# A change to a kernel

A Trainium2 kernel in raw Bass. Each change is traced through the code before it is run; then its result is given, and at the end why.

## The inputs

From the reference program:

~~~python
kernel_name = 'mk_sandwich_d1_jaxref_r4_5d108b'
~~~

The reference program's inputs, by name, type and shape:

~~~text
L0_attn_x: float32 [8, 2048, 256]
L0_attn_time_decay: float32 [256]
L0_attn_time_first: float32 [256]
L0_attn_time_mix_k: float32 [1, 1, 256]
L0_attn_time_mix_v: float32 [1, 1, 256]
L0_attn_time_mix_r: float32 [1, 1, 256]
L0_attn_Wk: float32 [256, 256]
L0_attn_Wv: float32 [256, 256]
L0_attn_Wr: float32 [256, 256]
L0_attn_Wo: float32 [256, 256]
L0_ffn_router_w: float32 [256, 8]
L0_ffn_w1: float32 [8, 256, 256]
L0_ffn_w2: float32 [8, 256, 256]
L0_ffn_shared_gate_up: float32 [256, 512]
L0_ffn_shared_down: float32 [256, 256]
L0_ffn_shared_gate_w: float32 [256, 1]
~~~

## The kernel

This version passes the check below. Parts that the changes do not touch are left out, as marked.

~~~python
from contextlib import ExitStack
import concourse.bass as bass
from concourse import mybir
ALU = mybir.AluOpType
ACT = mybir.ActivationFunctionType
AX_X = mybir.AxisListType.X
F32 = mybir.dt.float32
F32R = mybir.dt.float32r
BF16 = mybir.dt.bfloat16
U32 = mybir.dt.uint32
I32 = mybir.dt.int32
P = 128
TC = 512
# ... lines 14 to 16 left out
CARRY = 4
BLK = 256
XW = 272
def rwkv_moe(nc, x, decay, u_in, mix_k, mix_v, mix_r, wkT, wvT, wrT, woT, router, w1, w2,
             gate_up, down, gate_w, out):
    B, T, D = x.shape
    E = w1.shape[0]
    H = D // P
    N = B * T
    NCH = N // TC
    assert D == 256 and E == 8 and T == CARRY * TC
    RW = E + 2
    CAP = N + BLK
    C_W, C_POS, C_TOK, C_EXT = D, D + 2, D + 3, D + 4
    NEXT = XW - C_EXT
    SKIP = 2.0
    NF = N // BLK
    NB1 = NF + E - 1
    NB = 2 * NB1
    NBP = NB1 + 1
    NX, NYB = 16, 12
    LY = 2
    LTS = (6, 9)
    ROWS_HELD = max(LTS) + 1
    NPR = 4
    NPAIR = (NB1 + 1) // 2
    NJ = N // BLK
    x_v = x.rearrange("b (c j p) d -> (b c) p j d", j=NT, p=P)
    out_r = out.rearrange("b t d -> (b t) d")
    d_xd = [nc.dram_tensor(f"d_xd{s}", [E * CAP + BLK, XW], F32).ap() for s in range(2)]
    d_xs = nc.dram_tensor("d_xs", [E * CAP + BLK, D], F32).ap()
    d_ys = nc.dram_tensor("d_ys", [E * CAP + BLK, D], F32).ap()
    with ExitStack() as ctx:
        def sb(name, shape, dt=F32):
            return ctx.enter_context(nc.sbuf_tensor(name, shape, dt))
        def sem(name):
            return ctx.enter_context(nc.semaphore(name))
# ... lines 54 to 80 left out
        ee = sb("ee", [P, H, TC + 1])
# ... lines 82 to 85 left out
        h2n = sb("h2n", [P, NT, XW])
# ... lines 87 to 96 left out
        iotac = sb("iotac", [P, E])
# ... lines 98 to 111 left out
        idx = sb("idx", [P, NT, 8], U32)
# ... lines 113 to 119 left out
        tb = sb("tb", [P, 2, E])
        sgt = sb("sgt", [P, NT])
        posa = sb("posa", [P, 2 * NT])
        ixs = sb("ixs", [P, 2, 2 * NT], U32)
        toki = sb("toki", [P, NT], I32)
        tok = sb("tok", [P, NT])
        ext = sb("ext", [P, 2, NT, NEXT])
        sqw = sb("sqw", [P, NPR, 4])
        varw = sb("varw", [P, NPR, 4])
        rsw = sb("rsw", [P, NPR, 4])
        mh4 = sb("mh4", [P, 4])
        cnt = sb("cnt", [P, 2, E])
        nbk = sb("nbk", [P, 2, E])
        cum = sb("cum", [P, 2, E])
        wstep = sb("wstep", [P, 2, E])
# ... lines 135 to 141 stand in the diff
        PS = [ctx.enter_context(nc.psum_tensor(f"PS{i}", [P, TC], F32)) for i in range(8)]
        pK = [PS[1], PS[0]]
        pV = [PS[1], PS[0]]
        pR = [PS[6], PS[4]]
        pO = [PS[6], PS[5]]
        pG = [PS[7], PS[1]]
        pU = [PS[0], PS[3]]
        pT1 = [PS[2], PS[3]]
        pRK = PS[4]
# ... lines 151 to 170 left out
        s_const = sem("s_const")
# ... lines 172 to 221 left out
        s_rkh = sem("s_rkh")
        s_rkl = sem("s_rkl")
# ... lines 224 to 234 left out
        s_sg = sem("s_sg")
        s_rk = sem("s_rk")
        s_gt = sem("s_gt")
        s_up = sem("s_up")
        s_hs = sem("s_hs")
        s_mul = sem("s_mul")
        s_shh = sem("s_shh")
        s_shl = sem("s_shl")
        s_dn = sem("s_dn")
        s_ys = sem("s_ys")
        s_scy = sem("s_scy")
        s_sct = [sem(f"s_sct{k}") for k in range(2)]
        s_zt = sem("s_zt")
# ... lines 248 to 257 stand in the diff
        s_Tx = sem("s_Tx")
        s_xh = sem("s_xh")
        s_xl = sem("s_xl")
        s_hid = sem("s_hid")
        s_sil = sem("s_sil")
        s_w1h = sem("s_w1h")
        s_w1l = sem("s_w1l")
        s_ah = sem("s_ah")
        s_al2 = sem("s_al2")
# ... lines 267 to 269 left out
        s_sqw = sem("s_sqw")
        s_vaw = sem("s_vaw")
        s_rsw = sem("s_rsw")
        s_back = sem("s_back")
        s_backa = sem("s_backa")
        s_fin = sem("s_fin")
        R_LG, R_TOP, R_EX, R_IDX, R_IDF, R_MM = range(1, 7)
        NRO = 6
        L_POS, L_TB, L_PM, L_POSA, L_IX, L_P2, L_DST = range(1, 8)
# ... lines 279 to 285 stand in the diff
        def rows(t):
            return flat(t).rearrange("p (j d) -> p j d", j=NT)
        xb = [t[:, i * 2 * XW:(i + 1) * 2 * XW].bitcast(F32).rearrange("p (j d) -> p j d", j=2)
# ... lines 289 to 295 stand in the diff
        xk = [flat(t)[:, i * 2 * D:(i + 1) * 2 * D].rearrange("p (j d) -> p j d", j=2) for t in (ysh, xin) for i in range(2)]
        xTh = [hTh[:, 0, 0:TC], rkh[:, 0, :], hTh[:, 1, 0:TC]]
        xTl = [hTl[:, 0, 0:TC], rkl[:, 0, :], hTl[:, 1, 0:TC]]
        aTh = [h2h[:, 0, :], shh[:, 0, :], h2h[:, 1, :]]
        aTl = [h2l[:, 0, :], shl[:, 0, :], h2l[:, 1, :]]
        w1h = [shh[:, 1, :], rkh[:, 1, :], flat(woh)]
        w1l = [shl[:, 1, :], rkl[:, 1, :], flat(wol)]
        stf = st[:, :, :, :].rearrange("p k a t -> p (k a t)")
        tbf = stf[:, NT * XW:NT * XW + 4 * NBP].rearrange("p (k s b) -> p k s b", k=2, s=2)
        h2x = stf[:, 0:NT * XW].rearrange("p (j d) -> p j d", j=NT)
        room = (flat(al), flat(h2n))
        big = [t[:, 0:E * NBP].rearrange("p (b e) -> p b e", e=E) for t in room]
# ... lines 308 to 312 left out
        def landed(w):
            return s_yo[w % NYB], 32 * (w // NYB + 1)
# ... lines 315 to 318 left out
        def _(sp):
# ... lines 320 to 325 left out
            with nc.allow_non_contiguous_dma(reason="small vectors, once"):
                for i, v in enumerate((mix_k, mix_v, mix_r)):
                    sp.dma_start(vec[:, i, :], v.rearrange("o t (a p) -> p (o t a)", p=P)).then_inc(s_vec, 16)
                load_weights(0)
                for i, v in enumerate((u_in, decay)):
                    sp.dma_start(vec[:, 3 + i, :], v.rearrange("(a p) -> p a", p=P)).then_inc(s_vec, 16)
                load_weights(1)
                sp.wait_ge(s_const, NCONST)
                sp.dma_start(rwf[:, :, 0:E], src_mat(router)).then_inc(s_rwf, 16)
# ... lines 335 to 365 stand in the diff
                    if i:
                        sp.wait_ge(s_we, 32 * (i // 2))
                    for k, src in enumerate((w1[i // 2], w2[i // 2])):
                        sp.dma_start(raw[:, k * H * D:(k + 1) * H * D].rearrange("p (a n) -> p a n", a=H), src_mat(src)
                                     ).then_inc(s_we, 16)
                if 0 < i < NCH:
                    sp.wait_ge(s_nx, n(i - 1, NT, NT))
                    sp.dma_start(xin[:, :, :], x_v[i]).then_inc(s_x, 16)
# ... lines 374 to 385 stand in the diff
                s = b // NB1
                r = sp.value_load(tabx[0:1, s, b % NB1:b % NB1 + 1], min_val=0, max_val=E * CAP)
                first_row[b % ROWS_HELD] = r
                sp.dma_start(xb[b % NX], d_xd[s][bass.ds(r, BLK), :].rearrange("(p j) d -> p j d", p=P)
                             ).then_inc(s_xb[b % NX], 16)
            def load_result(w):
                if w >= NYB:
                    sp.wait_ge(*landed(w - NYB))
                rows_in = d_xs if w < NB1 else d_ys
                sp.dma_start(yb[w % NYB], rows_in[bass.ds(first_row[w % ROWS_HELD], BLK), :].rearrange("(p j) d -> p j d", p=P)
# ... lines 396 to 423 stand in the diff
            for w in range(NB - NYB, NB):
                sp.wait_ge(*landed(w))
        @block.gpsimd
        def _(pool):
            g = nc.gpsimd
            g.memset(ident[:, :], 0.0).then_inc(s_const, 1)
            g.memset(lowf[:, :], 1.0).then_inc(s_const, 1)
            pool.wait_ge(s_const, 2)
            g.affine_select(out=ident[:, :], in_=ident[:, :], compare_op=ALU.not_equal, fill=1.0,
                            base=0, pattern=[[-1, P]], channel_multiplier=1).then_inc(s_const, 1)
            g.affine_select(out=lowf[:, :], in_=lowf[:, :], compare_op=ALU.is_gt, fill=0.0,
                            base=0, pattern=[[1, P]], channel_multiplier=-1).then_inc(s_const, 1)
            g.memset(rwf[:, :, :], 0.0).then_inc(s_const, 1)
            g.memset(mhalf[:, :], -0.5).then_inc(s_const, 1)
            g.memset(zero[:, :], 0.0).then_inc(s_const, 1)
            g.memset(mh4[:, :], -0.5).then_inc(s_const, 1)
            g.memset(ext[:, :, :, :], 0.0).then_inc(s_const, 1)
            g.memset(oneb[:, :], 1.0).then_inc(s_const, 1)
            g.memset(ones8[:, :], 1.0).then_inc(s_const, 1)
            g.iota(ioti[:, :], [[1, NBP]], base=0, channel_multiplier=0).then_inc(s_const, 1)
            g.iota(toki[:, :], [[P, NT]], base=0, channel_multiplier=1).then_inc(s_const, 1)
            for e in range(E):
# ... lines 446 to 456 stand in the diff
                g.tensor_scalar(var[:, w, :], mvw[:, :, 1], EPS, None, ALU.add).then_inc(s_va[w], 1)
                g.tensor_scalar(nm, mvw[:, :, 0], -1.0, None, ALU.mult).then_inc(s_va[w], 1)
                pool.wait_ge(s_va[w], n(c, 2, 2))
                g.tensor_tensor(rstd[:, w, :], var[:, w, :], mhalf[:, :], ALU.pow).then_inc(s_rs[w], 1)
                pool.wait_ge(s_rs[w], c + 1)
                g.tensor_tensor(nb[:, w, :], nm, rstd[:, w, :], ALU.mult).then_inc(s_nb[w], 1)
            def scale_in(c):
                if c:
                    pool.wait_ge(s_nx, n(c - 1, NT, NT))
# ... lines 466 to 470 left out
            def scale_o(m):
# ... lines 472 to 474 left out
                g.tensor_scalar(var[:, 1, :], sq[:, 0, :], 1.0 / D, EPS, ALU.mult, ALU.add).then_inc(s_va[1], 1)
                pool.wait_ge(s_va[1], m + 1)
                g.tensor_tensor(rstd[:, 1, :], var[:, 1, :], mhalf[:, :], ALU.pow).then_inc(s_rs[1], 1)
            def scale_h2(m):
# ... lines 479 to 481 left out
                g.tensor_scalar(var[:, 2, :], sq[:, 1, :], 1.0 / D, EPS, ALU.mult, ALU.add).then_inc(s_va[2], 1)
# ... lines 483 to 485 left out
                g.tensor_tensor(nb[:, 2, :], nmx[:, m % 4, :], rstd[:, 2, :], ALU.mult).then_inc(s_nb[2], 1)
                if m >= 2:
                    pool.wait_ge(s_exc, m - 1)
                g.tensor_tensor(ext[:, m % 2, :, 0], var[:, 2, :], rstd[:, 2, :], ALU.mult).then_inc(s_ex, 1)
                g.tensor_scalar(ext[:, m % 2, :, 1], nmx[:, m % 4, :], -1.0, None, ALU.mult).then_inc(s_ex, 1)
            def scatter(m, s):
                if s == 0:
                    pool.wait_ge(s_h2, n(m, NT, NT))
                    pool.wait_ge(s_ex, n(m, 2, 2))
                    g.tensor_copy(h2n_of(m)[:, :, C_EXT:XW], ext[:, m % 2, :, :]).then_inc(s_exc, 1)
# ... lines 496 to 498 left out
                for j in range(NT):
                    k = s * NT + j
                    g.indirect_dma_start(d_xd[s], bass.IndirectOffsetOnAxis(ap=ixs[:, m % 2, k:k + 1], axis=0),
                                         h2n_of(m)[:, j, :], None).then_inc(s_sct[s], 16)
            def shared_scatter(m):
                pool.wait_ge(s_pl, n(m, NPL, L_IX))
                for j in range(NT):
                    pool.wait_ge(s_ys, n(m, NT, j + 1))
                    g.indirect_dma_start(d_xs, bass.IndirectOffsetOnAxis(ap=ixs[:, m % 2, j:j + 1], axis=0),
                                         ysh_of(m)[:, j, :], None).then_inc(s_scy, 16)
            scale_in(0)
            for i in range(NCH + 3):
                if on(i - 4):
                    scale_o(i - 4)
                if on(i - 5):
                    scatter(i - 5, 0)
                    scatter(i - 5, 1)
                if on(i - 4):
                    scale_h2(i - 4)
                if 0 < i < NCH:
# ... lines 519 to 529 stand in the diff
            scatter(NCH - 2, 0)
            scatter(NCH - 1, 0)
            scatter(NCH - 2, 1)
            shared_scatter(NCH - 2)
            shared_scatter(NCH - 1)
            scatter(NCH - 1, 1)
            def rows_at(w, j, col):
                return bass.IndirectOffsetOnAxis(ap=xb[w % NX][:, j, col:col + 1].bitcast(U32), axis=0)
            def sums_out(w):
                pool.wait_ge(s_y, 2 * (w + 1))
                for j in range(2):
                    g.indirect_dma_start(d_ys, rows_at(w, j, C_POS), yb[w % NYB][:, j, :], None,
                                         bounds_check=E * CAP - 1, oob_is_err=False).then_inc(s_yo[w % NYB], 16)
            def last_scale(q):
                many = min(2, NB1 - 2 * q)
                at = slice(0, 2 * many)
                pool.wait_ge(s_sqw, 2 * (2 * q + many))
                if q >= NPR:
                    pool.wait_ge(s_fin, 4 * (q - NPR + 1))
                g.tensor_scalar(varw[:, q % NPR, at], sqw[:, q % NPR, at], 1.0 / D, EPS, ALU.mult, ALU.add).then_inc(s_vaw, 1)
                pool.wait_ge(s_vaw, q + 1)
                g.tensor_tensor(rsw[:, q % NPR, at], varw[:, q % NPR, at], mh4[:, at], ALU.pow).then_inc(s_rsw, 1)
            def tokens_out(v):
                w = NB1 + v
                pool.wait_ge(s_fin, 2 * (v + 1))
                for j in range(2):
                    g.indirect_dma_start(out_r, rows_at(w, j, C_TOK), yb[w % NYB][:, j, :], None,
                                         bounds_check=N - 1, oob_is_err=False).then_inc(s_yo[w % NYB], 16)
            for w in range(NB1):
                sums_out(w)
            for q in range(NPAIR + 1):
                if q < NPAIR:
                    last_scale(q)
                for v in (2 * q - 2, 2 * q - 1):
                    if 0 <= v < NB1:
                        tokens_out(v)
        @block.scalar
        def _(act):
            A = nc.scalar
            copy = A.copy
# ... lines 570 to 627 left out
            def own_exp(i):
                act.wait_ge(s_dl, i + 1)
                first = int(i % CARRY == 0)
                for a in range(H):
                    A.activation(ee[:, a, first:TC], dl[:, a, first:TC], ACT.Exp, bias=vec[:, 3, a:a + 1]
# ... lines 633 to 723 left out
            def rw_high(i):
# ... lines 725 to 727 left out
                copy(rkh[:, :, :], ee[:, :, 0:TC]).then_inc(s_rkh, 1)
            act.wait_ge(s_vec, 16 * 5)
            A.activation(posw[:, :], vec[:, 4, :], ACT.Exp).then_inc(s_aprep, 1)
            act.wait_ge(s_const, NCONST)
# ... lines 732 to 735 left out
            high_mix(2, ee)
# ... lines 737 to 801 left out
            h2_high(z)
            A.preload_act_table(ACT.Silu)
            gate(y)
            A.preload_act_table_set("natural_log_exp_and_others")
            gate_weight(z)
            routed_exps(z)
            shared_high(y)
            A.preload_act_table(ACT.Silu)
            gate(z)
# ... lines 811 to 817 stand in the diff
                    act.wait_ge(s_vaw, q - NPR + 1)
                act.wait_ge(s_y, 2 * (w + 1))
                for j in range(2):
                    if 2 * v + j >= 2:
                        act.wait_ge(s_sqw, 2 * v + j - 1)
                    A.activation(sqo[:, 0, j, :], yb[w % NYB][:, j, :], ACT.Square,
                                 accum_out=sqw[:, q % NPR, 2 * k + j:2 * k + j + 1]).then_inc(s_sqw, 1)
            def back_second(v):
                w = NB1 + v
                act.wait_ge(s_xb[w % NX], 16 * (w // NX + 1))
                if v >= 4:
                    act.wait_ge(s_fin, 2 * (v - 3))
                A.activation(xk[v % 4][:, 1, :], xb[w % NX][:, 1, 0:D], ACT.Identity, bias=xb[w % NX][:, 1, C_EXT + 1:C_EXT + 2],
                             scale=xb[w % NX][:, 1, C_EXT:C_EXT + 1]).then_inc(s_backa, 1)
# ... lines 832 to 838 stand in the diff
                    copy(xTh[t % 3], PS[t % 2][:, :]).then_inc(s_xh, 1)
                    base = act.value_load(tabp[0:1, t // NB1, t % NB1:t % NB1 + 1], min_val=0, max_val=(E - 1) * 1024)
                    copy(w1h[t % 3], weh[:, bass.ds(base, H * D)]).then_inc(s_w1h, 1)
                u = t - 3
                if 0 <= u < NB:
                    act.wait_ge(s_hid, u + 1)
                    if u >= 3:
                        act.wait_ge(s_al2, u - 2)
                    A.activation(sil[u % 3], hidB[u % 3][:, :], ACT.Silu).then_inc(s_sil, 1)
# ... lines 848 to 851 left out
                if t - 7 >= NB1:
                    last_squares(t - 7 - NB1)
                    back_second(t - 7 - NB1)
        @block.vector
        def _(dve):
            V = nc.vector
            temp = (al, be, ee)
            def mix(i):
                dve.wait_ge(s_wld[i // 2], 32)
                src = flat(stage[i // 2])[:, (i % 2) * H * D:(i % 2 + 1) * H * D]
                for s in range(2):
                    for a in range(H):
                        m = vec[:, i, a:a + 1] if s == 0 else omm[:, i, a:a + 1]
                        V.tensor_scalar(flat(temp[i])[:, (s * H + a) * D:(s * H + a + 1) * D],
                                        src[:, a * D:(a + 1) * D], m, None, ALU.mult).then_inc(s_tmp, 1)
            def low_part(lo, src, hi):
                V.tensor_tensor(lo, src, hi.bitcast(F32), ALU.subtract).then_inc(s_wl, 1)
            def all_of(t):
                return t[:, :, :].rearrange("p a n -> p (a n)")
            def centred(k, rows_of):
                if k:
                    dve.wait_ge(s_cen, NCN * k)
                V.tensor_reduce(wom[:, :], rows_of, AX_X, ALU.add).then_inc(s_cen, 1)
                dve.wait_ge(s_cen, n(k, NCN, 1))
                V.tensor_scalar(wom[:, :], wom[:, :], 1.0 / D, None, ALU.mult).then_inc(s_cen, 1)
                dve.wait_ge(s_cen, n(k, NCN, 2))
                for a in range(H):
                    V.tensor_scalar(rows_of[:, a, :], rows_of[:, a, :], wom[:, a:a + 1], None, ALU.subtract
# ... lines 880 to 909 left out
            def running_max(i):
                if i:
                    dve.wait_ge(s_rkl, i)
                    dve.wait_ge(s_den, i)
                    dve.wait_ge(s_num, i)
                if i % CARRY == 0:
                    V.memset(ee[:, :, 0:1], -1e30).then_inc(s_cy, 1)
                    V.memset(st[:, :, :, 0:1], 0.0).then_inc(s_cy, 1)
                else:
                    dve.wait_ge(s_pc, i)
                    V.tensor_copy(ee[:, :, 0], pc[:, :]).then_inc(s_cy, 1)
                    V.tensor_copy(st[:, :, :, 0:1], st[:, :, :, TC:TC + 1]).then_inc(s_cy, 1)
                dve.wait_ge(s_cy, n(i, 2, 2))
                for a in range(H):
                    dve.wait_ge(s_k, n(i, 2, a + 1))
                    V.tensor_tensor_scan(ee[:, a, 1:TC + 1], negw[:, a:a + 1].to_broadcast([P, TC]),
                                         kk[:, a, :], ee[:, a, 0:1], ALU.add, ALU.max).then_inc(s_pm, 1)
            def step_up(i):
# ... lines 928 to 930 left out
                V.tensor_copy(pc[:, :], ee[:, :, TC]).then_inc(s_pc, 1)
                V.tensor_tensor(dl[:, :, :], kk[:, :, :], ee[:, :, 0:TC], ALU.subtract).then_inc(s_dl, 1)
            def residual(m):
# ... lines 934 to 936 left out
                for j in range(NT):
                    V.scalar_tensor_tensor(out=x1[:, j, :], in0=o_tile(j), scalar=rstd[:, 1, j:j + 1],
                                           in1=x1[:, j, :], op0=ALU.mult, op1=ALU.add).then_inc(s_x1, 1)
            def sums(i):
                dve.wait_ge(s_be, i + 1)
                dve.wait_ge(s_al, i + 1)
                for a in range(H):
                    V.tensor_tensor_scan(st[:, 0, a, 1:TC + 1], al[:, a, :], be[:, a, :], st[:, 0, a, 0:1],
                                         ALU.mult, ALU.add).then_inc(s_scb, 1)
            def weighed(i):
                dve.wait_ge(s_be, i + 1)
                dve.wait_ge(s_v, n(i, 2, 2))
                V.tensor_tensor(kk[:, :, :], be[:, :, :], vv[:, :, :], ALU.mult).then_inc(s_bv, 1)
            def weighed_sums(i):
                dve.wait_ge(s_al, i + 1)
                dve.wait_ge(s_bv, i + 1)
                for a in range(H):
                    V.tensor_tensor_scan(st[:, 1, a, 1:TC + 1], al[:, a, :], kk[:, a, :], st[:, 1, a, 0:1],
                                         ALU.mult, ALU.add).then_inc(s_scn, 1)
            def denominator(i):
                dve.wait_ge(s_E, n(i, 2, 2))
                if i % CARRY == 0:
                    V.memset(ee[:, :, 0:1], 1.0).then_inc(s_e0, 1)
# ... lines 960 to 962 left out
                V.scalar_tensor_tensor(out=be[:, :, :], in0=ee[:, :, 0:TC], scalar=EBOUND, in1=st[:, 0, :, 0:TC],
                                       op0=ALU.min, op1=ALU.add).then_inc(s_den, 1)
            def own_value(i):
# ... lines 966 to 970 left out
                V.scalar_tensor_tensor(out=dl[:, :, :], in0=ee[:, :, 0:TC], scalar=EBOUND, in1=vv[:, :, :],
                                       op0=ALU.min, op1=ALU.mult).then_inc(s_ev, 1)
            def numerator(i):
                dve.wait_ge(s_ev, i + 1)
                dve.wait_ge(s_scn, n(i, 2, 2))
                V.tensor_tensor(dl[:, :, :], dl[:, :, :], st[:, 1, :, 0:TC], ALU.add).then_inc(s_num, 1)
            def turned_low(c):
# ... lines 978 to 986 left out
                for a in range(H):
                    dve.wait_ge(s_hh, n(c, 3, a + 2))
                    V.tensor_tensor(hTl[:, a, 1:TC + 1], pT1[a][:, :], hTh[:, a, 1:TC + 1].bitcast(F32),
                                    ALU.subtract).then_inc(s_hl, 1)
            def h2_low(m):
                for a in range(H):
                    dve.wait_ge(s_h2h, n(m, 2, a + 1))
                    V.tensor_tensor(h2l_of(m)[:, a, :], pT2_of(m)[a][:, :], h2h_of(m)[:, a, :].bitcast(F32), ALU.subtract
                                    ).then_inc(s_h2l, 1)
            def route(m):
# ... lines 997 to 1004 left out
                V.tensor_reduce(lg[:, :, :], parts.rearrange("p j s e -> p j e s"), AX_X, ALU.add).then_inc(s_ro, 1)
                dve.wait_ge(s_ro, n(m, NRO, R_LG))
                for j in range(NT):
                    last = V.max(top[:, j, :], lg[:, j, 0:E])
                last.then_inc(s_ro, 1)
                dve.wait_ge(s_ro, n(m, NRO, R_TOP))
                V.tensor_tensor(ex[:, :, :], top[:, :, :], top[:, :, 0:1].to_broadcast([P, NT, E]), ALU.subtract
                                ).then_inc(s_ro, 1)
                for j in range(NT):
                    last = V.max_index(idx[:, j, :], top[:, j, :], lg[:, j, 0:E])
                last.then_inc(s_ro, 1)
# ... lines 1016 to 1018 left out
                experts = iota8[:, :].unsqueeze(1).to_broadcast([P, NT, E])
                V.tensor_tensor(mm[:, 0, :, :], experts, idf[:, :, 0:1].to_broadcast([P, NT, E]), ALU.is_equal)
                V.tensor_tensor(mm[:, 1, :, :], experts, idf[:, :, 1:2].to_broadcast([P, NT, E]), ALU.is_equal
                                ).then_inc(s_ro, 1)
            def place(m):
                dve.wait_ge(s_rk, m + 1)
                V.tensor_tensor(pos[:, :, :, :], pRK[:, 0:2 * NT * E].rearrange("p (s j e) -> p s j e", s=2, j=NT),
                                tb[:, :, :].unsqueeze(2).to_broadcast([P, 2, NT, E]), ALU.add).then_inc(s_pl, 1)
                dve.wait_ge(s_pl, n(m, NPL, L_POS))
                V.tensor_tensor(tb[:, :, :], tb[:, :, :],
                                pRK[:, 2 * NT * E:2 * (NT + 1) * E].rearrange("p (s e) -> p s e", s=2), ALU.add
                                ).then_inc(s_pl, 1)
                V.tensor_tensor(pm[:, :, :, :], mm[:, :, :, :], pos[:, :, :, :], ALU.mult).then_inc(s_pl, 1)
                dve.wait_ge(s_pl, n(m, NPL, L_PM))
                V.tensor_reduce(posa[:, :], pm[:, :, :, :].rearrange("p s j e -> p (s j) e"), AX_X, ALU.add
# ... lines 1034 to 1046 left out
                V.tensor_copy(h2n_of(m)[:, :, C_POS].bitcast(U32), posa[:, NT:2 * NT]).then_inc(s_pl, 1)
                V.tensor_scalar(h2n_of(m)[:, :, C_TOK].bitcast(U32), tok[:, :], float(m * TC), None, ALU.add).then_inc(s_pl, 1)
            def weights(m):
# ... lines 1050 to 1053 left out
                V.tensor_reduce(ssum[:, m % 2, 0, :], pw[:, :, :], AX_X, ALU.add).then_inc(s_wt, 1)
                V.tensor_scalar(ssum[:, m % 2, 1, :], sgt[:, :], 1.0, None, ALU.add).then_inc(s_wt, 1)
# ... lines 1056 to 1061 left out
                V.tensor_tensor(h2n_of(m)[:, :, C_W:C_W + 2], pw[:, :, 0:2], ssum[:, m % 2, 0, :].unsqueeze(2).to_broadcast([P, NT, 2]),
                                ALU.mult).then_inc(s_wt, 1)
            def gated(i):
                dve.wait_ge(s_num, i + 1)
                dve.wait_ge(s_tr, n(i, 2, 2))
                V.scalar_tensor_tensor(out=dl[:, :, :], in0=tr[:, :, :], scalar=1.0, in1=dl[:, :, :],
                                       op0=ALU.add, op1=ALU.mult).then_inc(s_q, 1)
            def receptance(i):
                dve.wait_ge(s_r0, i + 1)
                dve.wait_ge(s_q, i + 1)
                V.tensor_tensor(ee[:, :, 0:TC], be[:, :, :], dl[:, :, :], ALU.mult).then_inc(s_rw, 1)
            def receptance_low(i):
                dve.wait_ge(s_rkh, i + 1)
                if i:
                    dve.wait_ge(s_O, n(i - 1, 2, 2))
                V.tensor_tensor(rkl[:, :, :], ee[:, :, 0:TC], rkh[:, :, :].bitcast(F32), ALU.subtract).then_inc(s_rkl, 1)
            def shared(m):
                for f in range(H):
                    dve.wait_ge(s_hs, n(m, 2, f + 1))
                    dve.wait_ge(s_up, n(m, 2, f + 1))
                    V.tensor_tensor(hf[:, f, :], hf[:, f, :], pU[f][:, :], ALU.mult).then_inc(s_mul, 1)
            def shared_low(m):
# ... lines 1084 to 1086 left out
                for f in range(H):
                    V.tensor_tensor(shl[:, f, :], hf[:, f, :], shh[:, f, :].bitcast(F32), ALU.subtract
# ... lines 1089 to 1091 left out
            V.tensor_scalar(omm[:, :, :], vec[:, 0:3, :], -1.0, 1.0, ALU.mult, ALU.add).then_inc(s_prep, 1)
            dve.wait_ge(s_aprep, 1)
            V.tensor_scalar(negw[:, :], posw[:, :], -1.0, None, ALU.mult).then_inc(s_prep, 1)
# ... lines 1095 to 1103 left out
            V.tensor_reduce(wom[:, :], wo_in, AX_X, ALU.add).then_inc(s_prep, 1)
            dve.wait_ge(s_prep, 3)
            V.tensor_scalar(wom[:, :], wom[:, :], 1.0 / D, None, ALU.mult).then_inc(s_prep, 1)
            dve.wait_ge(s_prep, 4)
            for a in range(H):
                V.tensor_scalar(x1[:, a, :], wo_in[:, a, :], wom[:, a:a + 1], 0.5, ALU.subtract, ALU.mult
                                ).then_inc(s_tmp, 1)
            dve.wait_ge(s_wld[3], 16)
            dve.wait_ge(s_tmp, 14)
            centred(0, flat(dl)[:, 0:H * D].rearrange("p (a n) -> p a n", a=H))
            dve.wait_ge(s_const, NCONST)
            V.tensor_copy(iotb[:, :], ioti[:, :]).then_inc(s_prep, 1)
            V.tensor_copy(tok[:, :], toki[:, :]).then_inc(s_prep, 1)
            V.tensor_scalar(iot2[:, :], ioti[:, :], float(BLK), None, ALU.mult).then_inc(s_tb0, 1)
            dve.wait_ge(s_wh, 4)
            low_part(all_of(wol), x1[:, 0:2, :].rearrange("p j d -> p (j d)"), all_of(woh))
            dve.wait_ge(s_wh, 5)
            low_part(all_of(wgl), flat(tr), all_of(wgh))
            dve.wait_ge(s_wh, 6)
            low_part(all_of(wdl), flat(dl)[:, 0:H * D], all_of(wdh))
            dve.wait_ge(s_aprep, 3)
            V.tensor_tensor(rwp[:, :, RW:2 * RW], rwf[:, :, :], rwp[:, :, 0:RW].bitcast(F32), ALU.subtract
                            ).then_inc(s_prep, 1)
            dve.wait_ge(s_prep, 7)
# ... lines 1128 to 1134 stand in the diff
                    route(i - 5)
                if on(i - 3):
                    step_up(i - 3)
                if i % 2 and 1 <= i // 2 <= E:
                    expert_centred(i // 2 - 1)
                if on(i - 5):
                    place(i - 5)
                    weights(i - 5)
                if on(i - 4):
                    residual(i - 4)
# ... lines 1145 to 1194 left out
            place(z)
            counted()
            weights(z)
            shared_low(y)
            def blocks_of(h):
                V.tensor_tensor(bigj[h], cnt[:, h, :].unsqueeze(2).to_broadcast([P, E, NJ]),
                                iot2[:, 0:NJ].unsqueeze(1).to_broadcast([P, E, NJ]), ALU.is_gt).then_inc(s_tb, 1)
                dve.wait_ge(s_tb, n(h, NTB, 2))
                V.tensor_reduce(nbk[:, h, :], bigj[h], AX_X, ALU.add).then_inc(s_tb, 1)
# ... lines 1204 to 1228 stand in the diff
            dve.wait_ge(s_tb0, 1)
            blocks_of(0)
            ends_of(0)
            experts_of(0)
# ... lines 1233 to 1239 stand in the diff
                col = C_W + w // NB1
                for j in range(2):
                    t = yb[w % NYB][:, j, :]
                    V.scalar_tensor_tensor(out=t, in0=outB[w % 3][:, j * D:(j + 1) * D], scalar=xb[w % NX][:, j, col:col + 1],
                                           in1=t, op0=ALU.mult, op1=ALU.add).then_inc(s_y, 1)
            def back(v):
                w = NB1 + v
                if v >= 4:
                    dve.wait_ge(s_fin, 2 * (v - 3))
                V.tensor_scalar(xk[v % 4][:, 0, :], xb[w % NX][:, 0, 0:D], xb[w % NX][:, 0, C_EXT:C_EXT + 1], xb[w % NX][:, 0, C_EXT + 1:C_EXT + 2],
                                ALU.mult, ALU.add).then_inc(s_back, 1)
            def final(v):
                w, q, k = NB1 + v, v // 2, v % 2
# ... lines 1253 to 1255 left out
                for j in range(2):
                    t = yb[w % NYB][:, j, :]
                    V.scalar_tensor_tensor(out=t, in0=t, scalar=rsw[:, q % NPR, 2 * k + j:2 * k + j + 1],
                                           in1=xk[v % 4][:, j, :], op0=ALU.mult, op1=ALU.add).then_inc(s_fin, 1)
            for t in range(NB + 9):
                if t == 9:
                    dve.wait_ge(s_sct[0], 16 * NT * NCH)
                    dve.wait_ge(s_sct[1], 16 * NT * NCH)
                    blocks_of(1)
                if t == 11:
                    ends_of(1)
                if t == 13:
                    experts_of(1)
# ... lines 1269 to 1275 stand in the diff
                        dve.wait_ge(s_hid, t - 2)
                    V.tensor_tensor(xTl[t % 3], PS[t % 2][:, :], xTh[t % 3].bitcast(F32), ALU.subtract).then_inc(s_xl, 1)
                    base = dve.value_load(tabp[0:1, t // NB1, t % NB1:t % NB1 + 1], min_val=0, max_val=(E - 1) * 1024)
                    V.tensor_copy(w1l[t % 3], wel[:, bass.ds(base, H * D)]).then_inc(s_w1l, 1)
                u = t - 3
                if 0 <= u < NB:
                    dve.wait_ge(s_ah, u + 1)
                    if u >= 3:
                        dve.wait_ge(s_yp, u - 2)
                    V.tensor_tensor(aTl[u % 3], sil[u % 3], aTh[u % 3].bitcast(F32), ALU.subtract).then_inc(s_al2, 1)
                if 0 <= t - 6 < NB:
                    y_out(t - 6)
                if 0 <= t - 8 - NB1 < NB1:
                    back(t - 8 - NB1)
                if t - 9 >= NB1:
                    final(t - 9 - NB1)
        @block.tensor
        def _(pe):
# ... lines 1294 to 1298 left out
            def product(out_ap, terms, first=True, last=True):
# ... lines 1300 to 1323 left out
            def out_product(m, half):
                if m == 0:
                    pe.wait_ge(s_wl, 4)
                pe.wait_ge(s_rkh, m + 1)
                pe.wait_ge(s_rkl, m + 1)
# ... lines 1329 to 1377 left out
            pe.wait_ge(s_const, NCONST)
# ... lines 1379 to 1465 left out
            gate_up_product(z, 1, 0, pU, s_up)
            free((y, s_mul, 2, 2))
            gate_up_product(z, 1, 1, pU, s_up)
            free((w, s_ys, NT, 2))
            down(y, 0)
            free((z, s_h2l, 2, 1))
            down(y, 1)
            free((z, s_h2l, 2, 2))
            down(z, 0)
# ... lines 1475 to 1481 stand in the diff
                    pe.wait_ge(s_xl, t - 1)
                for a in range(H):
                    for j in range(2):
                        ins = nc.tensor.transpose(PS[t % 2][:, a * D + j * P:a * D + (j + 1) * P],
                                                  xb[t % NX][:, j, a * P:(a + 1) * P], ident[:, :])
                ins.then_inc(s_Tx, 1)
            def block_hidden(u):
                pe.wait_ge(s_w1h, u + 1)
                pe.wait_ge(s_w1l, u + 1)
# ... lines 1491 to 1504 left out
            def block_out(w, e):
# ... lines 1506 to 1510 left out
                for j in range(2):
                    todo = []
                    for f in range(2):
                        at = slice(f * D + j * P, f * D + (j + 1) * P)
                        cols = bass.ds(e + (2 + f) * D, D)
                        todo += [(ah[:, at], weh[:, cols]), (ah[:, at], wel[:, cols]), (al_[:, at], weh[:, cols])]
                    for k, (l, r) in enumerate(todo):
                        ins = mm_(outB[w % 3][:, j * D:(j + 1) * D], l, r, start=(k == 0), stop=(k == len(todo) - 1))
                ins.then_inc(s_yp, 1)
            for t in range(NB + 5):
                if t < NB:
                    block_in(t)
                if 0 <= t - 2 < NB:
                    if t == 2:
                        pe.wait_ge(s_ys, n(NCH - 1, NT, NT))
# ... lines 1526 to 1532 stand in the diff
_VECTORS = ["L0_attn_time_decay", "L0_attn_time_first", "L0_attn_time_mix_k", "L0_attn_time_mix_v",
            "L0_attn_time_mix_r"]
_TURNED = ["L0_attn_Wk", "L0_attn_Wv", "L0_attn_Wr", "L0_attn_Wo"]
_FFN = ["L0_ffn_router_w", "L0_ffn_w1", "L0_ffn_w2", "L0_ffn_shared_gate_up", "L0_ffn_shared_down",
        "L0_ffn_shared_gate_w"]
def kernel(**inputs):
    import numpy as _np
    import concourse.bacc as _bacc
    from concourse import mybir as _mybir
# ... lines 1542 to 1544 left out
    for name in ["L0_attn_x"] + _VECTORS + _TURNED + _FFN:
# ... lines 1546 to 1548 left out
        args.append(nc.dram_tensor(f"in_{name}", a.shape, _mybir.dt.from_np(a.dtype), kind="ExternalInput").ap())
# ... lines 1550 to 1554 left out
~~~

## The check

Each version is built for the chip and then run in the instruction-level simulator with its race detector on. The run must end, and the outputs must be finite and agree with the reference within bounds. A version can fail by a data race, a semaphore race, a deadlock, NaN or inf, wrong values, a read of memory that it has not written, or a refusal by the build. The simulator fills memory that was never written with NaN and refuses most reads of bytes that still belong to an earlier tile.

## Change 1, to the kernel above

~~~diff
--- before.py
+++ after.py
@@ -135,7 +135,8 @@
         ones8 = sb("ones8", [P, E])
         tabx = sb("tabx", [P, 2, NBP], I32)
         tabp = sb("tabp", [P, 2, NBP], I32)
-        tail = sb("tail", [P, 2, E], I32)
+        first = sb("first", [P, 2, E])
+        zt = sb("zt", [P, XW])
         ioti = sb("ioti", [P, NBP], I32)
         iotb = sb("iotb", [P, NBP])
         iot2 = sb("iot2", [P, NBP])
@@ -248,10 +249,7 @@
         s_tb = sem("s_tb")
         s_tb0 = sem("s_tb0")
         s_tab = sem("s_tab")
-        s_tail = sem("s_tail")
-        s_tail2 = sem("s_tail2")
-        s_tail3 = sem("s_tail3")
-        s_tail4 = sem("s_tail4")
+        s_pad = sem("s_pad")
         s_xb = [sem(f"s_xb{i}") for i in range(NX)]
         s_yo = [sem(f"s_yo{i}") for i in range(NYB)]
         s_yl = [sem(f"s_yl{i}") for i in range(NYB)]
@@ -279,7 +277,7 @@
         NPL = 7
         W_SUM, W_SG, W_CW = range(2, 5)
         NWT = 4
-        NCONST = 16
+        NCONST = 17
         NCN = 4
         def n(c, per, k):
             return c * per + k
@@ -289,7 +287,6 @@
               for places in ((0, 1, 2, 3, 4), (5, 6), (7,)) for t in (wah, wal) for i in places]
         sil = [flat(t)[:, i * 2 * D:(i + 1) * 2 * D] for t, i in ((al, 0), (be, 0), (al, 1))]
         hidB, outB = PS[2:5], PS[5:8]
-        zt = ee[:, :, :].rearrange("p a t -> p (a t)")[:, 0:2 * XW].rearrange("p (j d) -> p j d", j=2)
         yb = [flat(t)[:, i * 2 * D:(i + 1) * 2 * D].rearrange("p (j d) -> p j d", j=2)
               for i in range(2) for t in (kk, vv, tr, dl, nx, x1)]
         assert len(xb) == NX and len(yb) == NYB
@@ -335,31 +332,15 @@
                 sp.dma_start(rwf[:, :, E:E + 1], src_mat(gate_w)).then_inc(s_rwf, 16)
                 load_weights(2)
                 load_weights(3)
-            def tails():
+            def pads():
                 sp.wait_ge(s_zt, 2)
-                for s in range(2):
-                    sp.dma_start(d_xd[s][E * CAP:E * CAP + BLK, :].rearrange("(p j) d -> p j d", p=P), zt
-                                 ).then_inc(s_tail, 16)
-                sp.dma_start(d_xs[E * CAP:E * CAP + BLK, :].rearrange("(p j) d -> p j d", p=P), zt[:, :, 0:D]
-                             ).then_inc(s_tail3, 16)
-                sp.dma_start(d_ys[E * CAP:E * CAP + BLK, :].rearrange("(p j) d -> p j d", p=P), zt[:, :, 0:D]
-                             ).then_inc(s_tail4, 16)
-                sp.wait_ge(s_tab, 1)
-                ends = []
-                for e in range(E):
-                    r = sp.value_load(tail[0:1, 0, e:e + 1], min_val=0, max_val=E * CAP - BLK)
-                    sp.dma_start(d_xd[0][bass.ds(r, BLK), :].rearrange("(p j) d -> p j d", p=P), zt).then_inc(s_tail, 16)
-                    ends.append(r)
-                return ends
-            def shared_tails(ends):
-                for r in ends:
-                    sp.dma_start(d_xs[bass.ds(r, BLK), :].rearrange("(p j) d -> p j d", p=P), zt[:, :, 0:D]).then_inc(s_tail3, 16)
-            def tail_2(e):
-                r = sp.value_load(tail[0:1, 1, e:e + 1], min_val=0, max_val=E * CAP - BLK)
-                sp.dma_start(d_xd[1][bass.ds(r, BLK), :].rearrange("(p j) d -> p j d", p=P), zt).then_inc(s_tail2, 16)
-                sp.dma_start(d_ys[bass.ds(r, BLK), :].rearrange("(p j) d -> p j d", p=P), zt[:, :, 0:D]).then_inc(s_tail4, 16)
+                for rows, width in ((d_xd[0], XW), (d_xd[1], XW), (d_xs, D), (d_ys, D)):
+                    for e in range(E + 1):
+                        pad = rows[e * CAP:e * CAP + BLK, :].rearrange("(p j) d -> p j d", p=P)
+                        sp.dma_start(pad, zt[:, 0:width].unsqueeze(1).to_broadcast([P, 2, width])).then_inc(s_pad, 16)
             sp.wait_ge(s_wl, NP)
             sp.dma_start(x1[:, :, :], x_v[0]).then_inc(s_xr, 16)
+            pads()
             for i in range(NCH + 4):
                 if i % 2 == 0 and i // 2 < E:
                     raw = wel[:, i // 2 * 1024:(i // 2 + 1) * 1024].bitcast(F32)
@@ -374,12 +355,10 @@
                 if 0 < i - 3 < NCH:
                     sp.wait_ge(s_h2, n(i - 3 - 1, NT, NT))
                     sp.dma_start(x1[:, :, :], x_v[i - 3]).then_inc(s_xr, 16)
-            ends = tails()
-            sp.wait_ge(s_tab, 3)
+            sp.wait_ge(s_pad, 16 * 4 * (E + 1))
+            sp.wait_ge(s_tab, 2)
             sp.wait_ge(s_sct[0], 16 * NT * NCH)
-            sp.wait_ge(s_tail, 16 * (E + 2))
             first_row = {}
-            LATE = 20
             def load_block(b):
                 if b >= NX:
                     sp.wait_ge(*landed(b - NX))
@@ -396,28 +375,21 @@
                              ).then_inc(s_yl[w % NYB], 16)
             for b in range(NB + LY):
                 if b == NB1:
-                    sp.wait_ge(s_tab, 5)
+                    sp.wait_ge(s_tab, 4)
                     sp.wait_ge(s_sct[1], 16 * NT * NCH)
-                    sp.wait_ge(s_tail2, 16 * E)
                 if b == 10:
                     sp.wait_ge(s_up, n(NCH - 1, 2, 2))
                 if b == 14:
                     sp.wait_ge(s_dn, n(NCH - 1, 2, 2))
                 if b < NB:
                     load_block(b)
-                if b == LTS[0] - 2:
-                    shared_tails(ends)
-                if b >= LATE and (b - LATE) % 4 == 0 and (b - LATE) // 4 < E:
-                    tail_2((b - LATE) // 4)
                 due = [b - LY] if b >= LY and (b - LY) % NB1 >= LTS[(b - LY) // NB1] - LY else []
                 if b < NB and b % NB1 == LTS[b // NB1]:
                     due = list(range(b - LTS[b // NB1], b - LY + 1))
                 for w in due:
                     if w == 0:
                         sp.wait_ge(s_scy, 16 * NT * NCH)
-                        sp.wait_ge(s_tail3, 16 * (E + 1))
                     if w == NB1:
-                        sp.wait_ge(s_tail4, 16 * (E + 1))
                         for k in range(NB1 - NYB, NB1):
                             sp.wait_ge(*landed(k))
                     load_result(w)
@@ -446,11 +418,15 @@
                 last = g.memset(iota8[:, e:e + 1], float(e))
             last.then_inc(s_const, 1)
             for e in range(E):
-                last = g.memset(iotac[:, e:e + 1], float(e * CAP))
+                last = g.memset(iotac[:, e:e + 1], float(e * CAP + BLK))
             last.then_inc(s_const, 1)
             for e in range(E):
-                last = g.memset(tb[:, :, e:e + 1], float(e * CAP))
+                last = g.memset(tb[:, :, e:e + 1], float(e * CAP + BLK))
             last.then_inc(s_const, 1)
+            g.memset(wstep[:, :, E - 1:E], float(E * CAP)).then_inc(s_const, 1)
+            g.memset(zt[:, :], 0.0).then_inc(s_zt, 1)
+            pool.wait_ge(s_zt, 1)
+            g.memset(zt[:, C_POS:C_TOK + 1], SKIP).then_inc(s_zt, 1)
             pool.wait_ge(s_const, NCONST)
             def norm_scale(w, c, mvw, nm):
                 pool.wait_ge(s_mv[w], n(c, NT, NT))
@@ -519,11 +495,6 @@
                     scale_in(i)
                 if on(i - 6):
                     shared_scatter(i - 6)
-            pool.wait_ge(s_rkh, NCH)
-            pool.wait_ge(s_rkl, NCH)
-            g.memset(zt, 0.0).then_inc(s_zt, 1)
-            pool.wait_ge(s_zt, 1)
-            g.memset(zt[:, :, C_POS:C_TOK + 1], SKIP).then_inc(s_zt, 1)
             scale_o(NCH - 1)
             scale_h2(NCH - 1)
             shared_scatter(NCH - 3)
@@ -811,7 +782,7 @@
             shared_out(y)
             shared_high(z)
             shared_out(z)
-            act.wait_ge(s_tab, 3)
+            act.wait_ge(s_tab, 2)
             def last_squares(v):
                 w, q, k = NB1 + v, v // 2, v % 2
                 if q >= NPR:
@@ -832,7 +803,7 @@
             for t in range(NB + 7):
                 if t < NB:
                     if t == NB1:
-                        act.wait_ge(s_tab, 5)
+                        act.wait_ge(s_tab, 4)
                     act.wait_ge(s_Tx, t + 1)
                     if t >= 3:
                         act.wait_ge(s_hid, t - 2)
@@ -1128,7 +1099,6 @@
             dve.wait_ge(s_wl, NP)
             def counted():
                 dve.wait_ge(s_pl, NCH * NPL)
-                V.tensor_copy(tail[:, :, :], tb[:, :, :]).then_inc(s_tab, 1)
                 V.tensor_tensor(cnt[:, :, :], tb[:, :, :], iotac[:, :].unsqueeze(1).to_broadcast([P, 2, E]), ALU.subtract).then_inc(s_tb, 1)
             for i in range(NCH + 2):
                 if on(i - 5):
@@ -1204,25 +1174,28 @@
                 dve.wait_ge(s_tb, n(h, NTB, 3))
             def ends_of(h):
                 V.tensor_tensor_scan(cum[:, h, :], ones8[:, :], nbk[:, h, :], zero[:, 0:1], ALU.mult, ALU.add).then_inc(s_tb, 1)
-                V.tensor_scalar(wstep[:, h, :], nbk[:, h, :], -float(BLK), float(CAP), ALU.mult, ALU.add).then_inc(s_tb, 1)
+                V.scalar_tensor_tensor(out=first[:, h, :], in0=nbk[:, h, :], scalar=-float(BLK), in1=tb[:, h, :],
+                                       op0=ALU.mult, op1=ALU.add).then_inc(s_tb, 1)
                 dve.wait_ge(s_tb, n(h, NTB, 5))
                 V.tensor_tensor(big[h], iotb[:, :].unsqueeze(2).to_broadcast([P, NBP, E]),
                                 cum[:, h, :].unsqueeze(1).to_broadcast([P, NBP, E]), ALU.is_ge).then_inc(s_tb, 1)
-                dve.wait_ge(s_tb, n(h, NTB, 6))
+                V.tensor_tensor(wstep[:, h, 0:E - 1], first[:, h, 1:E], tb[:, h, 0:E - 1], ALU.subtract).then_inc(s_tb, 1)
+                dve.wait_ge(s_tb, n(h, NTB, 7))
             def experts_of(h):
                 V.tensor_reduce(tbf[:, 0, h, :], big[h], AX_X, ALU.add).then_inc(s_tb, 1)
-                dve.wait_ge(s_tb, n(h, NTB, 7))
+                dve.wait_ge(s_tb, n(h, NTB, 8))
                 V.tensor_tensor(big[h], big[h], wstep[:, h, :].unsqueeze(1).to_broadcast([P, NBP, E]), ALU.mult
                                 ).then_inc(s_tb, 1)
-                dve.wait_ge(s_tb, n(h, NTB, 8))
+                dve.wait_ge(s_tb, n(h, NTB, 9))
             def starts_of(h):
                 V.tensor_reduce(tbf[:, 1, h, :], big[h], AX_X, ALU.add).then_inc(s_tb, 1)
-                dve.wait_ge(s_tb, n(h, NTB, 9))
-                V.tensor_tensor(tbf[:, 1, h, :], tbf[:, 1, h, :], iot2[:, :], ALU.add).then_inc(s_tb, 1)
+                dve.wait_ge(s_tb, n(h, NTB, 10))
+                V.scalar_tensor_tensor(out=tbf[:, 1, h, :], in0=tbf[:, 1, h, :], scalar=first[:, h, 0:1], in1=iot2[:, :],
+                                       op0=ALU.add, op1=ALU.add).then_inc(s_tb, 1)
                 V.tensor_scalar(tabp[:, h, :], tbf[:, 0, h, :], float(E - 1), 1024.0, ALU.min, ALU.mult).then_inc(s_tab, 1)
-                dve.wait_ge(s_tb, n(h, NTB, 10))
+                dve.wait_ge(s_tb, n(h, NTB, 11))
                 V.tensor_scalar(tabx[:, h, :], tbf[:, 1, h, :], float(E * CAP), None, ALU.min).then_inc(s_tab, 1)
-            NTB = 9
+            NTB = 10
             dve.wait_ge(s_scb, n(z, 2, 2))
             dve.wait_ge(s_scn, n(z, 2, 2))
             dve.wait_ge(s_tb, 1)
@@ -1233,7 +1206,7 @@
             starts_of(0)
             shared(z)
             shared_low(z)
-            dve.wait_ge(s_tab, 3)
+            dve.wait_ge(s_tab, 2)
             def y_out(w):
                 dve.wait_ge(s_yp, w + 1)
                 dve.wait_ge(s_yl[w % NYB], 16 * (w // NYB + 1))
@@ -1269,7 +1242,7 @@
                 if t == 15:
                     starts_of(1)
                 if t == NB1:
-                    dve.wait_ge(s_tab, 5)
+                    dve.wait_ge(s_tab, 4)
                 if t < NB:
                     dve.wait_ge(s_xh, t + 1)
                     if t >= 3:
@@ -1475,7 +1448,7 @@
             free((z, s_mul, 2, 2))
             down(z, 1)
             pe.wait_ge(s_wl, NP + E)
-            pe.wait_ge(s_tab, 3)
+            pe.wait_ge(s_tab, 2)
             def block_in(t):
                 pe.wait_ge(s_xb[t % NX], 16 * (t // NX + 1))
                 if t >= 2:
@@ -1526,7 +1499,7 @@
                     block_hidden(t - 2)
                 w = t - 5
                 if w == NB1:
-                    pe.wait_ge(s_tab, 5)
+                    pe.wait_ge(s_tab, 4)
                 if w >= 0:
                     e = pe.value_load(tabp[0:1, w // NB1, w % NB1:w % NB1 + 1], min_val=0, max_val=(E - 1) * 1024)
                     block_out(w, e)
~~~

### Trace

1. Hunks in order.
   - SBUF: `tail` goes; `first` [P,2,E] F32 and a real `zt` [P,XW] arrive.
   - Semaphores: four `s_tail*` go; `s_pad` arrives.
   - `NCONST` goes from 16 to 17.
   - The `zt` alias over `ee` goes.
   - SP: `tails`, `shared_tails` and `tail_2` become `pads()`, called before the chunk loop; their waits go, and `s_tab` targets become 2 and 4.
   - Pool: `iotac` and `tb` start at `e * CAP + BLK`; `wstep` column E-1 is set; the `zt` memsets move to the front, losing the `s_rkh`/`s_rkl` waits.
   - ACT, DVE, PE: `s_tab` targets 3/5 become 2/4.
   - DVE: the `tail` copy goes, `first` and a new `wstep` are computed, the start formula changes, and `NTB` goes from 9 to 10.

2. Names and space. `first` is also a local in `own_exp` and a parameter of `product`; both shadow only inside their own functions. `rows` in `pads` is local to `pads`, so the outer `rows(t)` survives. The printed additions are 64 B for `first` plus 1088 B for `zt`, against 64 B removed with `tail`, about 1 KiB per partition. The full sum cannot be formed because many allocations are left out.

3. `NCONST`. The increments are: two memsets, two selects, `rwf`, `mhalf`, `zero`, `mh4`, `ext`, `oneb`, `ones8` (11), `ioti`, `toki` (13), `iota8`, `iotac`, `tb` (16), then `wstep` (17). The count equals the constant. DVE runs `dve.wait_ge(s_const, NCONST)` long before it reads `wstep`, so column 7 is both written and ordered.

4. `zt`. Pool writes zeros (`s_zt` 1), waits for 1, then writes `SKIP` into columns 258 and 259 (`s_zt` 2). SP waits for `s_zt` 2 before any pad DMA. Could SP stall there for ever? Before these memsets Pool waits only on `s_const` 2, which it supplies itself, so no cycle exists. Nothing printed writes `zt` again, so the DMA reads cannot meet a later write.

5. Pad DMA form. The source is `zt[:, 0:width].unsqueeze(1).to_broadcast([P, 2, width])`, a step of 0 over the middle dimension with partitions in dim 0. The Trainium skill's DMA page warns against a destination that names an element twice and says a source may repeat. The destination `(p j) d -> p j d` names each element once and its last dimension is contiguous. Widths match: 272 for `d_xd`, 256 for `d_xs` and `d_ys`.

6. `s_pad`. There are 4 tensors times 9 pads, so 36 DMAs and 576 in all; the wait is `16 * 4 * (E + 1)` = 576. The DMAs share a semaphore, and partial counts say nothing about which has landed, but the sole wait is for the full total. It stands before every `load_block` and `load_result`, and SP issues all of those loads. The removed `s_tail`, `s_tail2`, `s_tail3` and `s_tail4` waits guarded only writes that no longer exist.

7. Do pads race with scatters in DRAM? Pads cover rows [e*CAP, e*CAP+256) for e = 0..8. Token positions start at `tb` = e*CAP+256 and, with at most N tokens, end at e*CAP+256+N-1 = (e+1)*CAP-1. The sets are disjoint. The top pad ends at E*CAP+BLK-1, the tensor's last row. The `sums_out` bound `E * CAP - 1` still admits the largest position, 8*CAP-1.

8. Which rows do blocks read? `cnt` = `tb` - `iotac` is still the token count, because both gained BLK. `nbk` counts j with cnt > 256j, giving ceil(cnt/256). `first` = tb - 256*nbk.
   - For cnt = 300 in expert 2: nbk = 2, tb = 2*CAP+556, first = 2*CAP+44; blocks cover [2*CAP+44, 2*CAP+556). Rows 44 to 255 are pad and the rest are tokens.
   - For cnt = 0: nbk = 0 and first = tb, so no block.
   - For cnt = 256: first = e*CAP+256, so no pad row is used.
   - The extreme cnt = 1 gives first = e*CAP+1, inside the pad.

   No row is read unwritten in `d_xd`, and `d_xs` (scattered at the same first-choice positions) behaves alike. `d_ys` gets second-choice rows through `C_POS`, plus its pads.

9. Start formula. A block b of expert k should start at first[k] + 256*(b - cum[k-1]). The code gives first[0] + 256*b + the sum over e<k of (first[e+1] - tb[e]). Since tb[e] = first[e] + 256*nbk[e], the sum telescopes to first[k] - first[0] - 256*cum[k-1]. The two agree. Past the last expert, e = 7 adds E*CAP, the total exceeds E*CAP, and `ALU.min` gives the top pad. `tabp` clamps to expert 7, and zero rows with `SKIP` indices are dropped by the bounds checks. All values are integers well inside fp32's exact range unless N is huge.

10. `s_tb` counts. `counted` makes 1. For h=0: bigj 2, nbk 3, cum 4, first 5, big 6, wstep 7, tbf0 8, product 9, tbf1 10, sum 11. The waits are 2, 3, 5, 7, 8, 9, 10, 11. The `wstep` update is issued after the wait for 5, so `first` has landed; the product follows the wait for 7. For h=1, n(1,10,2) = 12 follows 11 exactly. `first[:, h, 0:1]` is an F32 [P,1] scalar written long before, and `tb` is final through `s_pl` in `counted`. VectorE takes the tensor inputs from SBUF, all starting at partition 0.

11. `s_tab`. Each half now yields two increments, `tabp` then `tabx`: 2 after h=0 and 4 after h=1. SP, ACT, DVE and PE wait for 2 at the start and 4 at the switch. All eight printed waits changed consistently.

12. Removed Pool waits `s_rkh`/`s_rkl` for NCH. They protected `ee` from the `zt` memset, which no longer touches it. Could they also have carried order for a consumer of Pool's signals, such as reuse of `st`? PE's `out_product` waits on `s_rkh` and `s_rkl`, and `scale_o(NCH-1)` works on that product, so the same order should arrive by data flow. The first waits of `scale_o` are left out. On SP, the dropped `s_zt` wait after the loop is covered by `s_sct[0]` for every chunk, which depends on the last h2 rows.

13. Weighing. No fault follows from the printed lines. The riskiest new access is the block load that reaches into pad rows below an expert's first token; `sp.wait_ge(s_pad, 16 * 4 * (E + 1))` together with first > e*CAP closes it. The residue is the unseen SBUF total and left-out waits. The forecast is that the version passes.

Verdict before the run: it passes the check (chance of passing: 88 in 100).

### Result

The version passed the check.

## Why change 1 passed

A near version produced NaN or inf:

~~~text
NonfiniteError: d_xd0 has 2448 nan elements, 3.515625%
~~~

From that version to this one (the hunks that bear on the fault; 9 others are left out):

~~~diff
--- before.py
+++ after.py
@@ -337,6 +333,13 @@
                 load_weights(2)
                 load_weights(3)
+            def pads():
+                sp.wait_ge(s_zt, 2)
+                for rows, width in ((d_xd[0], XW), (d_xd[1], XW), (d_xs, D), (d_ys, D)):
+                    for e in range(E + 1):
+                        pad = rows[e * CAP:e * CAP + BLK, :].rearrange("(p j) d -> p j d", p=P)
+                        sp.dma_start(pad, zt[:, 0:width].unsqueeze(1).to_broadcast([P, 2, width])).then_inc(s_pad, 16)
             sp.wait_ge(s_wl, NP)
             sp.dma_start(x1[:, :, :], x_v[0]).then_inc(s_xr, 16)
+            pads()
             for i in range(NCH + 4):
                 if i % 2 == 0 and i // 2 < E:
@@ -353,4 +356,5 @@
                     sp.wait_ge(s_h2, n(i - 3 - 1, NT, NT))
                     sp.dma_start(x1[:, :, :], x_v[i - 3]).then_inc(s_xr, 16)
+            sp.wait_ge(s_pad, 16 * 4 * (E + 1))
             sp.wait_ge(s_tab, 2)
             sp.wait_ge(s_sct[0], 16 * NT * NCH)
@@ -411,15 +415,17 @@
             g.iota(ioti[:, :], [[1, NBP]], base=0, channel_multiplier=0).then_inc(s_const, 1)
             g.iota(toki[:, :], [[P, NT]], base=0, channel_multiplier=1).then_inc(s_const, 1)
-            g.iota(rowi[:, :], [[1, 2]], base=0, channel_multiplier=2).then_inc(s_const, 1)
-            g.memset(dend[:, :, E - 1:E], -float(1 << 22)).then_inc(s_const, 1)
             for e in range(E):
                 last = g.memset(iota8[:, e:e + 1], float(e))
             last.then_inc(s_const, 1)
             for e in range(E):
-                last = g.memset(iotac[:, e:e + 1], float(e * CAP))
+                last = g.memset(iotac[:, e:e + 1], float(e * CAP + BLK))
             last.then_inc(s_const, 1)
             for e in range(E):
-                last = g.memset(tb[:, :, e:e + 1], float(e * CAP))
+                last = g.memset(tb[:, :, e:e + 1], float(e * CAP + BLK))
             last.then_inc(s_const, 1)
+            g.memset(wstep[:, :, E - 1:E], float(E * CAP)).then_inc(s_const, 1)
+            g.memset(zt[:, :], 0.0).then_inc(s_zt, 1)
+            pool.wait_ge(s_zt, 1)
+            g.memset(zt[:, C_POS:C_TOK + 1], SKIP).then_inc(s_zt, 1)
             pool.wait_ge(s_const, NCONST)
             def norm_scale(w, c, mvw, nm):
@@ -1172,45 +1175,30 @@
             def ends_of(h):
                 V.tensor_tensor_scan(cum[:, h, :], ones8[:, :], nbk[:, h, :], zero[:, 0:1], ALU.mult, ALU.add).then_inc(s_tb, 1)
-                V.tensor_scalar(wstep[:, h, :], nbk[:, h, :], -float(BLK), float(CAP), ALU.mult, ALU.add).then_inc(s_tb, 1)
+                V.scalar_tensor_tensor(out=first[:, h, :], in0=nbk[:, h, :], scalar=-float(BLK), in1=tb[:, h, :],
+                                       op0=ALU.mult, op1=ALU.add).then_inc(s_tb, 1)
                 dve.wait_ge(s_tb, n(h, NTB, 5))
                 V.tensor_tensor(big[h], iotb[:, :].unsqueeze(2).to_broadcast([P, NBP, E]),
                                 cum[:, h, :].unsqueeze(1).to_broadcast([P, NBP, E]), ALU.is_ge).then_inc(s_tb, 1)
-                dve.wait_ge(s_tb, n(h, NTB, 6))
+                V.tensor_tensor(wstep[:, h, 0:E - 1], first[:, h, 1:E], tb[:, h, 0:E - 1], ALU.subtract).then_inc(s_tb, 1)
+                dve.wait_ge(s_tb, n(h, NTB, 7))
             def experts_of(h):
                 V.tensor_reduce(tbf[:, 0, h, :], big[h], AX_X, ALU.add).then_inc(s_tb, 1)
-                dve.wait_ge(s_tb, n(h, NTB, 7))
+                dve.wait_ge(s_tb, n(h, NTB, 8))
                 V.tensor_tensor(big[h], big[h], wstep[:, h, :].unsqueeze(1).to_broadcast([P, NBP, E]), ALU.mult
                                 ).then_inc(s_tb, 1)
-                dve.wait_ge(s_tb, n(h, NTB, 8))
+                dve.wait_ge(s_tb, n(h, NTB, 9))
             def starts_of(h):
                 V.tensor_reduce(tbf[:, 1, h, :], big[h], AX_X, ALU.add).then_inc(s_tb, 1)
-                dve.wait_ge(s_tb, n(h, NTB, 9))
-                V.tensor_tensor(tbf[:, 1, h, :], tbf[:, 1, h, :], iot2[:, :], ALU.add).then_inc(s_tb, 1)
+                dve.wait_ge(s_tb, n(h, NTB, 10))
+                V.scalar_tensor_tensor(out=tbf[:, 1, h, :], in0=tbf[:, 1, h, :], scalar=first[:, h, 0:1], in1=iot2[:, :],
+                                       op0=ALU.add, op1=ALU.add).then_inc(s_tb, 1)
                 V.tensor_scalar(tabp[:, h, :], tbf[:, 0, h, :], float(E - 1), 1024.0, ALU.min, ALU.mult).then_inc(s_tab, 1)
-                dve.wait_ge(s_tb, n(h, NTB, 10))
+                dve.wait_ge(s_tb, n(h, NTB, 11))
                 V.tensor_scalar(tabx[:, h, :], tbf[:, 1, h, :], float(E * CAP), None, ALU.min).then_inc(s_tab, 1)
-            def ends_in_blocks(h):
-                V.tensor_tensor(dend[:, h, 0:E - 1], tb[:, h, 1:E], tb[:, h, 0:E - 1], ALU.subtract).then_inc(s_tb, 1)
-                V.tensor_tensor(big[h], iotb[:, :].unsqueeze(2).to_broadcast([P, NBP, E]),
-                                cum[:, h, :].unsqueeze(1).to_broadcast([P, NBP, E]), ALU.is_ge).then_inc(s_tb, 1)
-                dve.wait_ge(s_tb, n(h, NTB, 12))
-                V.tensor_tensor(big[h], big[h], dend[:, h, :].unsqueeze(1).to_broadcast([P, NBP, E]), ALU.mult
-                                ).then_inc(s_tb, 1)
-                dve.wait_ge(s_tb, n(h, NTB, 13))
-            def rows_to_skip(h):
-                V.tensor_reduce(left[:, h, :], big[h], AX_X, ALU.add).then_inc(s_tb, 1)
-                dve.wait_ge(s_tb, n(h, NTB, 14))
-                V.scalar_tensor_tensor(out=left[:, h, :], in0=left[:, h, :], scalar=tb[:, h, 0:1], in1=tbf[:, 1, h, :],
-                                       op0=ALU.add, op1=ALU.subtract).then_inc(s_tb, 1)
-                dve.wait_ge(s_tb, n(h, NTB, 15))
-                V.tensor_tensor(skip[:, h, :, :], rowf[:, :].unsqueeze(1).to_broadcast([P, NBP, 2]),
-                                left[:, h, :].unsqueeze(2).to_broadcast([P, NBP, 2]), ALU.is_ge).then_inc(s_tb, 1)
-                dve.wait_ge(s_tb, n(h, NTB, 16))
-                V.tensor_scalar(skip[:, h, :, :], skip[:, h, :, :], SKIP, None, ALU.mult).then_inc(s_skip, 1)
-            NTB = 15
+            NTB = 10
             dve.wait_ge(s_scb, n(z, 2, 2))
             dve.wait_ge(s_scn, n(z, 2, 2))
             dve.wait_ge(s_tb, 1)
-            dve.wait_ge(s_tb0, 2)
+            dve.wait_ge(s_tb0, 1)
             blocks_of(0)
             ends_of(0)
~~~

A block load always takes `BLK` = 256 rows, but an expert's token count is rarely a multiple of 256. The break would therefore come in a part-filled block that loads rows nothing wrote.

Here tokens start at `e * CAP + BLK`. The row `scalar=-float(BLK), in1=tb[:, h, :]` sets `first` = `tb` - 256·`nbk`, so the slack lies below the first token, inside [e·CAP, e·CAP+256). `pads()` fills those rows, and `sp.wait_ge(s_pad, 16 * 4 * (E + 1))` (36 DMAs, 576) stands before any block load. Past the last block, `tabx` clamps to the pad at E·CAP.

The near version starts at `float(e * CAP)`, so its slack lies after the last token. It has no pad writes, only a `skip` mask computed for later use, which does not stop the load from reading.

Its message fits: 2448 / 272 columns = 9 rows, and 2448 / 0.03515625 = 69632 = 256·272, one block of `d_xd0`. So 9 of 256 rows were unwritten, likely the tail of a first-choice block. The deciding rule, that unwritten memory holds NaN and a non-finite operand is reported, comes from the check and the message. What the near version does on a chip was not run.

The trace in hindsight. Steps 7 and 8 decided it: pad rows and token rows are disjoint, and every block starts above e·CAP. Recounting agrees: a count of 300 gives 2·CAP+556-512 = 2·CAP+44, and a count of 1 gives e·CAP+1. Step 6's 36·16 = 576 and step 10's run to 11, then 12 for the second half, also hold, as does step 9's telescoped sum.

Step 12 rested on left-out lines (`scale_o`'s first waits) and step 2 could not form the SBUF total. The pass settles both for the simulator and the build.

To carry over. When fixed-size block loads cover groups of runtime length, check that every slack row of a part-filled block is written, and waited for, before the load. Masking those rows at the output does not stop the load from reading them.
